# A change to a kernel

A Trainium2 kernel in raw Bass. Each change is traced through the code before it is run; then its result is given, and at the end why.

## The inputs

From the reference program:

~~~python
kernel_name = 'mk_flamingo_gated_d2_seqx_r4_e16a57'
~~~

The reference program's inputs, by name, type and shape:

~~~text
x: float32 [4, 1024, 256]
ctx_1024: float32 [4, 64, 256]
mask_Bx1x1xS2_bf1: bool [4, 1, 1, 64]
g_xattn: float32 [2]
g_ffn: float32 [2]
L0_xattn_Wq: float32 [256, 256]
L0_xattn_Wk: float32 [256, 256]
L0_xattn_Wv: float32 [256, 256]
L0_xattn_Wo: float32 [256, 256]
L0_ffn_input_ids: int32 [2, 128]
L0_ffn_gate_w: float32 [16, 256]
L0_ffn_gate_b: float32 [16]
L0_ffn_w13: float32 [16, 256, 256]
L0_ffn_w2: float32 [16, 256, 128]
L0_ffn_w13_s: float32 [256, 256]
L0_ffn_w2_s: float32 [256, 128]
L1_xattn_Wq: float32 [256, 256]
L1_xattn_Wkv: float32 [256, 512]
L1_xattn_Wout: float32 [256, 256]
L1_xattn_bout: float32 [256]
L1_ffn_weight: float32 [256, 256]
L1_ffn_ln_gamma: float32 [256]
L1_ffn_ln_beta: float32 [256]
~~~

## The kernel

This version passes the check below. Parts that the changes do not touch are left out, as marked.

~~~python
from contextlib import ExitStack
import concourse.bass as bass
from concourse import mybir
import numpy as np
ACT = mybir.ActivationFunctionType
ALU = mybir.AluOpType
AX = mybir.AxisListType
F32, F16, BF16 = mybir.dt.float32, mybir.dt.float16, mybir.dt.bfloat16
U8, U32 = mybir.dt.uint8, mybir.dt.uint32
RADD = bass.bass_isa.ReduceOp.add
RMAX = bass.bass_isa.ReduceOp.max
P = 128
B, L, D = 4, 1024, 256
CTX = 64
H, DH = 16, 16
KH = D // P
NT = B * L // P
CH = 512
TC = CH // P
# ... lines 20 to 24 left out
WS = 64.0
G = 4
NG = H // G
UNITS = B * NG
KEYS = CTX + L
KT = (KEYS + P - 1) // P
PARTS = 3
# ... lines 32 to 41 left out
class Ring:
# ... lines 43 to 46 left out
        self.by = [e for _, e in products]
# ... lines 48 to 51 left out
    def full(self, c, name):
        return c * len(self.names) + self.full_before + self.names.index(name) + 1
    def moved(self, c, name):
        at = self.names.index(name)
        e = self.by[at]
        return e, c * self.by.count(e) + self.moved_before[e] + self.by[:at + 1].count(e)
    def free(self, c, name):
        at = self.names.index(name)
# ... lines 60 to 64 left out
def hold(eng, sem, n, tick):
    eng.wait_ge(sem, n)
    eng.sem_inc(tick, 1)
class Order:
    def __init__(self, eng, sem, base):
        self.eng, self.sem, self.base, self.n = eng, sem, base, 0
    def mark(self, ins):
        self.n += 1
        ins.then_inc(self.sem, 1)
    def wait(self):
        self.eng.wait_ge(self.sem, self.base + self.n)
    def hold(self, tick):
        hold(self.eng, self.sem, self.base + self.n, tick)
def flamingo(nc, x, ctxT, mask, g_xattn, g_ffn, wqT0, wkT0, wvT0, woT0, gwT, gb, w13T, w2T, w13sT, w2sT,
             wq1, wkv1, wout1, bout1, wf, gamma1, beta1, out):
    q_parts = nc.dram_tensor("q_parts", [B, KH, 2, PARTS, G * DH, L], BF16, kind="Internal").ap()
    k_parts = nc.dram_tensor("k_parts", [B, KH, 2, PARTS, G * DH, KEYS], BF16, kind="Internal").ap()
    v_parts = nc.dram_tensor("v_parts", [UNITS, P, KT * G * 32], F32, kind="Internal").ap()
    with ExitStack() as ctx:
        def sb(name, shape, dt):
            return ctx.enter_context(nc.sbuf_tensor(name, shape, dt))
        ps = ctx.enter_context(nc.psum_tensor("ps", [P, 8, 512], F32))
        x_sb = sb("x_sb", [P, NT, D], F32)
        region0 = sb("region0", [P, NT * D], F32)
        region1 = sb("region1", [P, 13568], F32)
        region2 = sb("region2", [P, 13312], F32)
        small = sb("small", [P, 6656], F32)
        at = {}
        def view(region, name, shape, dt):
            size = 1
            for s in shape[1:]:
                size *= s
            words = size * mybir.dt.size(dt) // 4
            off = at.get(region.name, 0)
            at[region.name] = off + words
            assert off + words <= region.shape[1], (name, off + words)
            v = region[0:shape[0], off:off + words]
            if dt != F32:
                v = v.bitcast(dt)
            if len(shape) > 2:
                names = "abcd"[:len(shape) - 1]
                v = v.rearrange(f"p ({' '.join(names)}) -> p {' '.join(names)}",
                                **dict(zip(names[1:], shape[2:])))
            return v
        def reset(*regions):
            for r in regions:
                at[r.name] = 0
        s_tick = ctx.enter_context(nc.semaphore("tick"))
# ... lines 113 to 125 left out
        def tile_of(t):
            return x_sb[:, bass.ds(t, 1), :].rearrange("p a d -> p (a d)")
        LN_MARKS = 2
        def ln_vector(eng, order, c, eps, s_var, s_rstd, s_xn, free=None, dst=xn):
            for j in range(TC):
                ins = eng.bn_stats(stats[:, j, :], tile_of(c * TC + j))
            order.mark(ins)
            order.hold(s_tick)
            for j in range(TC):
                ins = eng.bn_aggr(mv[:, j, :], stats[:, j, :])
            order.mark(ins)
# ... lines 137 to 141 left out
            for j in range(TC):
                eng.tensor_scalar(dst[:, j, :], tile_of(c * TC + j), mv[:, j, 0:1], rstd[:, j:j + 1],
                                  ALU.subtract, ALU.mult).then_inc(s_xn, 1)
# ... lines 145 to 147 left out
        class Pe:
# ... lines 149 to 153 left out
            def wait_free(self, c, name):
                e, n = self.ring.free(c, name)
                self.eng.wait_ge(self.moved_sems[e], n)
# ... lines 157 to 159 left out
            def full(self, ins):
                ins.then_inc(self.full_sem, 1)
            def transpose_chunk(self, c, names, s_xn):
                for kh, name in enumerate(names):
# ... lines 164 to 169 left out
                    self.full(ins)
        def credit(ins, sem, n=1):
            ins.then_inc(sem, n)
        reset(region1, region2, small)
        kbd = view(region1, "kbd", [P, KH, B, 512], F32)
        prob = view(region1, "prob", [P, TC, H * CTX], F32)
        probT = view(region1, "probT", [P, H // 2, CH], F32)
        vbd = view(region1, "vbd", [P, B, H // 2 * 32], F32)
# ... lines 178 to 183 left out
        small_base = at["small"]
# ... lines 185 to 193 left out
        STAGES = 4
        stage = view(region0, "stage", [P, STAGES + 1, 3 * D], F32)
        with ExitStack() as sc:
            def sem(name):
                return sc.enter_context(nc.semaphore("p_" + name))
# ... lines 199 to 203 left out
            def _(sp):
                for dst, src in ((ctxT_sb, ctxT), (wkT_sb, wkT0), (wvT_sb, wvT0), (wqT_sb, wqT0), (woT_sb, woT0),
                                 (wf_sb[:], wf)):
                    sp.dma_start(dst, src.rearrange("(k p) n -> p k n", p=P)).then_inc(s_in, 16)
                sp.dma_start(mrow[0:1, :], mask.rearrange("b s -> (b s)").unsqueeze(0)).then_inc(s_in, 16)
                sp.wait_ge(s_in, 7 * 16)
# ... lines 210 to 257 left out
            def _(dve):
                order = Order(dve, s_self, 0)
                order.mark(nc.vector.memset(maskb[:], 0.0))
                dve.wait_ge(s_gate, 5 * 16 + 1)
                order.mark(nc.vector.tensor_scalar(boutb[:], boutb[:], tg[:, 1:2], None, ALU.mult))
                nc.vector.tensor_scalar(tgw[:], tg[:, 2:3], 1.0 / WS, None, ALU.mult)
                dve.wait_ge(s_in, 7 * 16)
                order.mark(nc.vector.tensor_scalar(mneg[0:1, :], mrow[0:1, :], -1.0, 3.0e38, ALU.add, ALU.mult))
                order.wait()
                order.mark(nc.vector.tensor_scalar(mneg[0:1, :], mneg[0:1, :], 10.0, None, ALU.mult))
# ... lines 268 to 272 left out
                order.mark(nc.vector.tensor_copy(kT_sb[:], ps[:, 0:KH, 0:B * CTX]))
                order.wait()
                dve.wait_ge(s_const, 1)
                for m in range(KH):
                    for j in range(8):
                        nc.vector.tensor_scalar(kbd[:, m, :, j * CTX:(j + 1) * CTX],
                                                kT_sb[:, m, :].rearrange("p (b k) -> p b k", b=B),
                                                bd[:, j:j + 1], None, ALU.mult)
                dve.wait_ge(s_v, B)
                for b in range(B):
                    for dup in range(2):
                        r = slice(64 * dup, 64 * dup + CTX)
# ... lines 285 to 287 left out
        at["small"] = small_base
# ... lines 289 to 295 left out
        junk = view(small, "junk", [P, 4], F32)
        with ExitStack() as sc:
            def sem(name):
                return sc.enter_context(nc.semaphore("a_" + name))
            queries = [("x0", "act"), ("x1", "act"), ("q0", "act"), ("q1", "act")]
            rest = [(f"pt{a}", "act") for a in range(8)] + [("oT0", "act"), ("oT1", "act"), ("o0", "dve"), ("o1", "dve")]
            CHUNKS, OF_ACT, OF_DVE = 2 * B, 14, 2
            ring_first = Ring(queries)
            ring = Ring(queries + rest, before=(4, 4, 0))
            ring_last = Ring(rest, before=(4 + (CHUNKS - 1) * 16, 4 + (CHUNKS - 1) * OF_ACT, (CHUNKS - 1) * OF_DVE))
            s_full, s_act, s_dve = sem("bank_full"), sem("act_moved"), sem("dve_moved")
            s_var, s_rstd, s_xn = sem("var"), sem("rstd"), sem("xn")
            s_scores, s_shift, s_exp, s_rsum, s_prob = (sem("scores"), sem("shifted"), sem("exp"), sem("rsum"), sem("prob"))
            s_self, s_vcur = sem("self"), sem("vcur")
            s_stage, s_high, s_staged = [sem(f"stage{i}") for i in range(STAGES + 1)], sem("high"), sem("staged")
# ... lines 311 to 314 left out
            def packed(t, k):
                return t[:, bass.ds(k, 1), :].rearrange("p a n -> p (a n)")
            @block.sync
            def _(sp):
                def load(at_, w13, w2):
                    sp.dma_start(stage[:, at_, 0:2 * D].rearrange("p (k n) -> p k n", k=KH),
                                 w13.rearrange("(k p) n -> p k n", p=P)).then_inc(s_stage[at_], 16)
                    sp.dma_start(stage[:, at_, 2 * D:3 * D], w2).then_inc(s_stage[at_], 16)
                load(STAGES, w13sT, w2sT)
                with sp.Fori(0, E // STAGES) as b:
                    for at_ in range(STAGES):
                        e = b * STAGES + at_
                        sp.wait_ge(s_staged, e + 1)
                        load(at_, w13T[:, bass.ds(e, 1), :].rearrange("p a n -> p (a n)"),
                             w2T[:, bass.ds(e, 1), :].rearrange("p a n -> p (a n)"))
# ... lines 330 to 335 left out
            def _(pool):
                def normalise(c):
                    for j in range(TC):
                        pool.wait_ge(s_rsum, c * TC + j + 1)
                        pr = prob[:, j, :].rearrange("p (h k) -> p h k", k=CTX)
                        nc.gpsimd.tensor_tensor(pr, pr, rsum[:, j, :].unsqueeze(2).to_broadcast([P, H, CTX]),
                                                ALU.mult).then_inc(s_prob, 1)
                def body(c, h, b, b_next, more):
                    if h == 0:
                        pool.wait_ge(s_act, c * OF_ACT + 4 + CREDIT)
                        nc.gpsimd.tensor_copy(vcur[:], vbd[:, bass.ds(b, 1), :].rearrange("p a n -> p (a n)")).then_inc(s_vcur, 1)
# ... lines 347 to 354 left out
            def _(act):
                credit(nc.scalar.activation(junk[:, 1:2], half[:, 0:1], ACT.Copy), s_act, CREDIT)
                def high(k, at_, n):
                    act.wait_ge(s_stage[at_], n * 32)
                    nc.scalar.activation(packed(w13h, k), stage[:, at_, 0:2 * D], ACT.Copy, scale=WS)
                    nc.scalar.activation(packed(w2h, k), stage[:, at_, 2 * D:3 * D], ACT.Copy, scale=WS).then_inc(s_high, 1)
                def move(rg, c, name, dst):
                    act.wait_ge(s_full, rg.full(c, name))
# ... lines 363 to 371 left out
                def move_probs(rg, c):
                    for a in range(8):
                        move(rg, c, f"pt{a}", probT[:, a, :])
# ... lines 375 to 377 left out
                def body(c, h, b, b_next, more):
                    move_queries(ring, c)
                    for expert in experts_beside(h, b):
                        high(*expert)
# ... lines 382 to 389 left out
                high(*SHARED)
                chunks(act, body)
                for expert in experts_beside(1, B - 1):
                    high(*expert)
# ... lines 394 to 396 left out
            def _(dve):
                credit(nc.vector.memset(junk[:, 2:3], 0.0), s_dve, CREDIT)
                credit(nc.vector.memset(junk[:, 3:4], 0.0), s_shift, 2)
                credit(nc.vector.memset(junk[:, 0:1], 0.0), s_staged, STAGES)
                def low(k, signal=True):
                    at_ = k[1]
                    dve.wait_ge(s_high, k[0] + 1)
                    nc.vector.scalar_tensor_tensor(out=packed(w13l, k[0]), in0=stage[:, at_, 0:2 * D], scalar=WS,
                                                   in1=packed(w13h, k[0]), op0=ALU.mult, op1=ALU.subtract)
                    ins = nc.vector.scalar_tensor_tensor(out=packed(w2l, k[0]), in0=stage[:, at_, 2 * D:3 * D], scalar=WS,
                                                         in1=packed(w2h, k[0]), op0=ALU.mult, op1=ALU.subtract)
                    if signal:
                        ins.then_inc(s_staged, 1)
                def shift(c, j, order):
# ... lines 411 to 413 left out
                    order.mark(nc.vector.tensor_reduce(nmx[:, j, :], s3, AX.X, ALU.max, negate=True))
# ... lines 415 to 418 left out
                def row_sum(c, j, order):
                    dve.wait_ge(s_exp, c * TC + j + 1)
                    order.mark(nc.vector.tensor_reduce(sums[:, j, :], prob[:, j, :].rearrange("p (h k) -> p h k", k=CTX),
# ... lines 422 to 424 left out
                def add(rg, period, c):
                    for k in range(2):
                        dve.wait_ge(s_full, rg.full(period, f"o{k}"))
                        xt = x_sb[:, bass.ds(c * TC + 2 * k, 2), :].rearrange("p t d -> p (t d)")
                        nc.vector.scalar_tensor_tensor(out=xt, in0=ps[:, rg.bank(f"o{k}"), :], scalar=tg[:, 0:1],
                                                       in1=xt, op0=ALU.mult, op1=ALU.add).then_inc(s_dve, 1)
# ... lines 431 to 439 left out
                def body(c, h, b, b_next, more):
                    order = Order(dve, s_self, c * EACH + FIRST)
                    if more:
                        ln_vector(nc.vector, order, c + 2, 1e-5, s_var, s_rstd, s_xn, free=(s_full, ring.full(c, "x1")))
# ... lines 444 to 448 left out
                ln_vector(nc.vector, order, 1, 1e-5, s_var, s_rstd, s_xn, free=(s_full, ring_first.full(0, "x1")))
# ... lines 450 to 457 left out
            def _(eng):
                sems = (s_full, s_act, s_dve)
                pe_first, pe, pe_last = (Pe(nc.tensor, rg, sems) for rg in (ring_first, ring, ring_last))
                def queries_of(pe, period, c):
                    for kh in range(KH):
# ... lines 463 to 468 left out
                        pe.full(ins)
                    for m in range(KH):
# ... lines 471 to 476 left out
                        pe.full(ins)
                def scores(c, b, j):
                    eng.wait_ge(s_shift, c * TC + j + 1)
                    for m in range(KH):
                        o = ps[:, 2 * (j % 2) + m, :]
                        nc.tensor.matmul(o, onesb[:], maskb[:, bass.ds(b, 1), :].rearrange("p a n -> p (a n)"),
                                         start=True, stop=False)
                        ins = nc.tensor.matmul(o, qT[:, m, j * P:(j + 1) * P],
                                               kbd[:, m, bass.ds(b, 1), :].rearrange("p a n -> p (a n)"),
                                               start=False, stop=True)
                    ins.then_inc(s_scores, 1)
                def transposed_probs(pe, period, c):
# ... lines 489 to 505 stand in the diff
                    for m in range(KH):
                        pe.wait_free(period, f"oT{m}")
                        pe.wait_moved(period, f"pt{4 * m + 3}")
                        for j in range(4):
                            a = 4 * m + j
                            ins = nc.tensor.matmul(pe.slot(f"oT{m}")[32 * j:32 * j + 32, :], vcur[:, a * 32:(a + 1) * 32],
                                                   probT[:, a, :], start=True, stop=True)
                        pe.full(ins)
                def outputs(pe, period):
                    pe.wait_moved(period, "oT1")
                    for k in range(2):
                        pe.wait_free(period, f"o{k}")
# ... lines 518 to 522 left out
                        pe.full(ins)
# ... lines 524 to 543 left out
        reset(region1, small)
        selE = view(region1, "selE", [P, E, P], BF16)
        s_buf = view(region1, "s_buf", [P, 2, CH], F32)
        t_buf = view(region1, "t_buf", [P, 2, CH], F32)
        h_buf = view(region1, "h_buf", [P, 2, CH], F32)
        hh = view(region1, "hh", [P, 2, CH], F16)
        hl = view(region1, "hl", [P, 2, CH], F16)
        zeros = view(region1, "zeros", [P, CH], BF16)
        xh = view(region1, "xh", [P, KH, 2 * CH], F16)
        xl = view(region1, "xl", [P, KH, 2 * CH], F16)
        cT = view(region1, "cT", [P, 2 * CH], BF16)
# ... lines 555 to 573 left out
        cparts = view(small, "cparts", [P, PARTS * E], BF16)
        junk = view(small, "junk", [P, 4], F32)
# ... lines 576 to 578 left out
        ct_early, ct_ps = (ps[0:PARTS * E, bank, D + 2 * E:D + 2 * E + P // 2].bitcast(BF16) for bank in (0, 3))
        with ExitStack() as sc:
            def sem(name):
                return sc.enter_context(nc.semaphore("e_" + name))
# ... lines 583 to 592 left out
            def slot(f):
                return bass.ds((f % (2 * TC)) * P, P)
# ... lines 595 to 603 left out
            def _(sp):
                sp.dma_start(gw_sb[:], gwT.rearrange("(k p) n -> p k n", p=P)).then_inc(s_in, 16)
                sp.dma_start(gbb[:], gb.partition_broadcast(P)).then_inc(s_in, 16)
                sp.wait_ge(s_in, 32)
            @block.gpsimd
            def _(pool):
# ... lines 610 to 615 left out
                for part in range(PARTS):
                    pool.wait_ge(s_const, 3 + part)
                    nc.gpsimd.affine_select(out=selE[:], in_=selE[:], compare_op=ALU.not_equal, fill=1.0, base=-E * part,
# ... lines 619 to 625 left out
            def _(act):
                act.wait_ge(s_const, 6)
                credit(nc.scalar.activation(junk[:, 1:2], half[:, 0:1], ACT.Copy), s_cT, 1)
                def high(f):
                    act.wait_ge(s_xT, f + 1)
                    nc.scalar.activation(xh[:, :, slot(f)], xT_ps, ACT.Copy).then_inc(s_xh, 1)
                def move_comb(f, src=ct_ps):
                    act.wait_ge(s_ct, f + 1)
                    nc.scalar.activation(cT[0:PARTS * E, slot(f)], src, ACT.Copy).then_inc(s_cT, 1)
                def silu(c, k, par):
                    act.wait_ge(s_gu, c * NE + k + 1)
                    nc.scalar.activation(s_buf[:, par, :], ps[:, 4 + 2 * par, :], ACT.Silu, scale=1.0 / WS).then_inc(s_silu, 1)
                def tile(f, begins, finishes):
                    if begins:
                        high(f)
                    if finishes:
                        move_comb(f - 1, ct_early)
                def chunk(c, route):
                    silu(c, 0, 0)
                    with act.Fori(0, TC) as t:
                        f, k = (c + 1) * TC + t, PER * t + 1
                        silu(c, k, 1)
                        if route:
                            high(f)
# ... lines 650 to 655 left out
            def _(dve):
                credit(nc.vector.memset(junk[:, 3:4], 0.0), s_yread, 1)
                credit(nc.vector.memset(junk[:, 2:3], 0.0), s_t, 1)
                dve.wait_ge(s_in, 32)
                dve.wait_ge(s_const, 6)
                nc.vector.tensor_scalar(gwh[:], gw_sb[:], WS, None, ALU.mult).then_inc(s_gw, 1)
                dve.wait_ge(s_gw, 1)
                nc.vector.scalar_tensor_tensor(out=gwl[:], in0=gw_sb[:], scalar=WS, in1=gwh[:], op0=ALU.mult,
                                               op1=ALU.subtract).then_inc(s_gw, 1)
                def norm(f):
                    order = Order(dve, s_norm, f * 2)
                    order.mark(nc.vector.bn_stats(stats[:, 0, :], tile_of(f)))
                    order.hold(s_tick)
                    order.mark(nc.vector.bn_aggr(mv[:, 0, :], stats[:, 0, :]))
# ... lines 670 to 672 left out
                    nc.vector.tensor_scalar(xn[:, 0, :], tile_of(f), mv[:, 0, 0:1], rstd[:, 0:1],
                                            ALU.subtract, ALU.mult).then_inc(s_xn, 1)
# ... lines 675 to 677 left out
                def negate(f):
                    dve.wait_ge(s_lg, f + 1)
                    nc.vector.tensor_scalar(nlg[:], lg_ps, -1.0 / WS, None, ALU.mult).then_inc(s_nlg, 1)
                def choose(f):
                    order = Order(dve, s_front, f * FRONT)
                    def step(ins):
                        order.mark(ins)
# ... lines 685 to 688 left out
                    order.mark(nc.vector.tensor_tensor(biased[:], sg[:], gbb[:], ALU.add))
                    order.hold(s_tick)
                    order.mark(nc.vector.max(top[:], biased[:]))
                    order.hold(s_tick)
# ... lines 693 to 697 left out
                def weigh(f):
                    order = Order(dve, s_front, f * FRONT + CHOOSE)
                    def step(ins):
                        order.mark(ins)
                        order.wait()
                    step(nc.vector.tensor_reduce(chosen[:], eq[:].rearrange("p r e -> p e r"), AX.X, ALU.add))
                    step(nc.vector.tensor_tensor(comb[:], chosen[:], sg[:], ALU.mult))
                    step(nc.vector.tensor_reduce(csum[:, 0:1], comb[:], AX.X, ALU.add))
                    step(nc.vector.reciprocal(csum[:, 1:2], csum[:, 0:1]))
                    step(nc.vector.tensor_scalar(comb[:], comb[:], csum[:, 1:2], ROUTE_SCALE, ALU.mult, ALU.mult))
# ... lines 708 to 713 left out
                def hidden(c, k, par):
# ... lines 715 to 717 left out
                    if not (isinstance(k, int) and k == 0):
                        t = t_buf[:, par, :]
                        nc.vector.tensor_tensor(t, ps[:, CB, :], s_buf[:, par, :], ALU.mult).then_inc(s_t, 1)
                        dve.wait_ge(s_t, c * E + k + 1)
                    order.mark(nc.vector.scalar_tensor_tensor(out=h_buf[:, par, :], in0=ps[:, 5 + 2 * par, :],
                                                              scalar=1.0 / WS, in1=t, op0=ALU.mult, op1=ALU.mult))
                    order.wait()
                    order.mark(nc.vector.tensor_copy(hh[:, par, :], h_buf[:, par, :]))
# ... lines 726 to 736 left out
                def chunk(c, route):
# ... lines 738 to 745 left out
                    xt = x_sb[:, bass.ds(c * TC, TC), :].rearrange("p t d -> p (t d)")
                    nc.vector.scalar_tensor_tensor(out=xt, in0=ps[:, 0:2, :].rearrange("p a n -> p (a n)"), scalar=tgw[:, 0:1],
                                                   in1=xt, op0=ALU.mult, op1=ALU.add).then_inc(s_yread, 1)
                chunks(dve, tile, chunk)
            @block.tensor
            def _(pe):
# ... lines 752 to 766 left out
                def comb_transposed(f, dst=ct_ps):
                    hold(pe, s_cp, f + 1, s_tick)
                    nc.tensor.transpose(dst, cparts[:], identb[:]).then_inc(s_ct, 1)
                def gate_up(c, k, par):
                    def w(t, kh, half_):
                        return t[:, bass.ds(k, 1), kh * D + half_ * P:kh * D + half_ * P + P].rearrange("p a n -> p (a n)")
                    cols = bass.ds((c % 2) * CH, CH)
                    for half_ in range(2):
                        o = ps[:, 4 + 2 * par + half_, :]
                        n = 0
                        for kh in range(KH):
                            for wt, xt in ((w13h, xh), (w13h, xl), (w13l, xh)):
                                ins = nc.tensor.matmul(o, w(wt, kh, half_), xt[:, kh, cols], start=n == 0, stop=n == 5)
                                n += 1
                    if not (isinstance(k, int) and k == 0):
                        pe.wait_ge(s_t, c * E + k)
                        ins = nc.tensor.matmul(ps[:, CB, :], selE[:, bass.ds(k - 1, 1), :].rearrange("p a n -> p (a n)"),
                                               cT[:, cols], start=True, stop=True)
                    ins.then_inc(s_gu, 1)
                def down(c, k, par, last=False):
                    pe.wait_ge(s_h, c * NE + k + 1)
                    for j in range(TC):
                        o = ps[:, j // 2, (j % 2) * D:(j % 2 + 1) * D]
                        for n, (ht, wt) in enumerate(((hh, w2h), (hh, w2l), (hl, w2h))):
                            ins = nc.tensor.matmul(o, ht[:, par, j * P:(j + 1) * P],
                                                   wt[:, bass.ds(k, 1), :].rearrange("p a n -> p (a n)"),
# ... lines 793 to 803 left out
                def chunk(c, route):
# ... lines 805 to 809 left out
                    with pe.Fori(0, TC) as t:
                        f, k = (c + 1) * TC + t, PER * t + 1
                        for i in range(PER):
                            gate_up(c, k + i, (1 + i) % 2)
                            if i == 1 and route:
                                logits(f)
                            down(c, k + i - 1, i % 2)
                            if i == 0 and route:
                                pe.wait_ge(s_cT, f + 1)
                                transposes(f)
                            if i == PER - 1 and route:
                                comb_transposed(f)
# ... lines 822 to 829 stand in the diff
        wout_sb = view(region2, "wout", [P, KH, D], F32)
        region2_base = at["region2"]
        w_sb = view(region2, "w", [P, KH, 3 * D], F32)
        wh = view(region2, "wh", [P, KH, 3 * D], F16)
        wl = view(region2, "wl", [P, KH, 3 * D], F16)
        c_sb = view(region2, "c", [P, KH, B * CTX], F32)
        ch = view(region2, "ch", [P, KH, B * CTX], F16)
        cl = view(region2, "cl", [P, KH, B * CTX], F16)
        rest = view(small, "rest", [P, 2, CH], F32)
        xn_halves = (xn, view(small, "xn_half1", [P, TC, D], F32))
        junk = view(small, "junk", [P, 4], F32)
        KCH = ((0, CH), (CH, CH), (2 * CH, CTX))
        VT = ((0, 2), (2, 2), (4, 2), (6, 1), (7, 1), (8, 1))
        with ExitStack() as sc:
            def sem(name):
                return sc.enter_context(nc.semaphore("r_" + name))
            QN = [f"q{m}{h}" for h in range(2) for m in range(KH)]
            KN = [f"k{m}{n}" for n in range(3) for m in range(KH)]
            ring = Ring([(f"x{k}{h}", "dve") for h in range(2) for k in range(KH)] + [(n, "dve") for n in QN + KN] +
                        [(f"v{n}", "act") for n in range(len(VT))])
            N_ACT, N_SPLIT = len(VT), len(QN + KN)
# ... lines 851 to 880 stand in the diff
                def context(b):
                    pool.wait_ge(s_act, b * N_ACT + CREDIT)
                    nc.gpsimd.tensor_copy(xch[:, :, 0:CTX], ch[:, :, bass.ds(b * CTX, CTX)])
                    nc.gpsimd.tensor_copy(xcl[:, :, 0:CTX], cl[:, :, bass.ds(b * CTX, CTX)]).then_inc(s_ctx, 1)
                for h in range(2):
                    ln_pool(nc.gpsimd, h, s_var, s_rstd)
                pool.wait_ge(s_wsplit, 1)
                with pool.Fori(0, B - 1) as b:
                    context(b)
                    for h in range(2):
                        ln_pool(nc.gpsimd, (b + 1) * 2 + h, s_var, s_rstd)
                context(B - 1)
            @block.scalar
            def _(act):
                credit(nc.scalar.activation(junk[:, 1:2], half[:, 0:1], ACT.Copy), s_act, CREDIT)
                act.wait_ge(s_const, 2)
                act.wait_ge(s_in, 4 * 16)
                nc.scalar.activation(wh[:], w_sb[:], ACT.Copy, scale=WS)
                nc.scalar.activation(ch[:], c_sb[:], ACT.Copy).then_inc(s_whigh, 1)
                with act.Fori(0, B) as b:
                    for h in range(2):
                        for k in range(KH):
# ... lines 903 to 915 stand in the diff
                        nc.scalar.activation(vs[0:rows, t0:t0 + nt, :, 0:DH],
                                             ps[0:rows, ring.bank(f"v{n}"), 0:nt * D].rearrange("p (t h d) -> p t h d", t=nt, d=DH),
                                             ACT.Copy, scale=1.0 / WS).then_inc(s_act, 1)
            @block.vector
            def _(dve):
                credit(nc.vector.memset(junk[:, 2:3], 0.0), s_dve, CREDIT)
                def batch(b, more):
                    order = Order(dve, s_self, b * SELF + 2 * LN_MARKS)
                    for h in range(2):
                        for k in range(KH):
                            dve.wait_ge(s_xhigh, b * 2 * KH + h * KH + k + 1)
                            cols = slice(CTX + h * CH, CTX + (h + 1) * CH)
                            nc.vector.tensor_tensor(xcl[:, k, cols], ps[:, ring.bank(f"x{k}{h}"), :], xch[:, k, cols],
                                                    ALU.subtract).then_inc(s_dve, 1)
# ... lines 930 to 944 stand in the diff
                            ln_vector(nc.vector, order, (b + 1) * 2 + h, 1e-5, s_var, s_rstd, s_xn, dst=xn_halves[h])
                    assert not more or order.n == SELF
                order = Order(dve, s_self, 0)
                for h in range(2):
                    ln_vector(nc.vector, order, h, 1e-5, s_var, s_rstd, s_xn, dst=xn_halves[h])
                dve.wait_ge(s_whigh, 1)
                nc.vector.scalar_tensor_tensor(out=wl[:], in0=w_sb[:], scalar=WS, in1=wh[:], op0=ALU.mult, op1=ALU.subtract)
                nc.vector.tensor_tensor(cl[:], c_sb[:], ch[:], ALU.subtract).then_inc(s_wsplit, 1)
                with dve.Fori(0, B - 1) as b:
                    batch(b, True)
                batch(B - 1, False)
            @block.tensor
            def _(eng):
                pe = Pe(nc.tensor, ring, (s_full, s_act, s_dve))
                with eng.Fori(0, B) as b:
                    for h in range(2):
                        for k in range(KH):
# ... lines 962 to 967 left out
                            pe.full(ins)
                    pe.wait_moved(b, "x11")
                    eng.wait_ge(s_wsplit, 1)
                    for name in QN + KN:
                        m, n = int(name[1]), int(name[2])
                        off, size = KCH[n]
# ... lines 974 to 976 left out
                        w0, x0 = (0, CTX + off) if name[0] == "q" else (D, off)
                        n = 0
                        for kh in range(KH):
                            for wt, xt in ((wh, xch), (wh, xcl), (wl, xch)):
                                ins = nc.tensor.matmul(pe.slot(name)[:, 0:size], wt[:, kh, w0 + m * P:w0 + (m + 1) * P],
                                                       xt[:, kh, x0:x0 + size], start=n == 0, stop=n == 5)
                                n += 1
                        pe.full(ins)
                    for n, (t0, nt) in enumerate(VT):
                        pe.wait_free(b, f"v{n}")
                        for t in range(t0, t0 + nt):
                            rows = min(P, KEYS - t * P)
# ... lines 989 to 995 left out
                        pe.full(ins)
        reset(region1, small)
        at["region2"] = region2_base
        at["region0"] = 0
        o_norm = view(region0, "o_norm", [P, UNITS, L // P, G * DH], F32)
        NBUF = 3
        qa = view(region1, "qa", [P, NBUF, G, L], BF16)
        ka = view(region1, "ka", [P, NBUF, G, KEYS], BF16)
        vg = view(region2, "vg", [P, NBUF, KT * G * 32], F32)
        pT = view(region2, "pT", [P, 2, G, CH], F32)
        oTs = view(small, "oTs", [P, L], F32)
        mTs = view(small, "mTs", [PARTS * G, L], BF16)
        diag = view(small, "diag", [P, G * P], BF16)
        nmp = view(small, "nmp", [P, L // P, G, 3], F32)
        nm = view(small, "nm", [P, L // P, G], F32)
        nrest = view(small, "nrest", [P, L // P, G], F32)
        mparts = view(small, "mparts", [P, L // P, PARTS * G], BF16)
        rc = view(small, "rc", [P, 2, TC * G], F32)
        junk = view(small, "junk", [P, 4], F32)
        S_BANKS, O_BANK = (0, 1, 6), 7
        FREE = len(S_BANKS)
        MR = STACK + PARTS
        S_SHARE, MT_SHARE = 0.86, 0.94
        s_list = []
        for qt in range(L // P):
            n = CTX + qt * P
            if n * G <= CH:
                s_list.append((qt, 0, G, 0, n, 1))
            elif n * 2 <= CH:
                s_list += [(qt, h, 2, 0, n, 1) for h in (0, 2)]
            elif n <= CH:
                s_list += [(qt, h, 1, 0, n, 1) for h in range(G)]
            else:
                s_list += [(qt, h, 1, i * n // 2, n // 2, 1 + i) for h in range(G) for i in range(2)]
            s_list.append((qt, 0, G, n, P, 0))
# ... lines 1031 to 1069 left out
        with ExitStack() as sc:
            def sem(name):
                return sc.enter_context(nc.semaphore("c_" + name))
# ... lines 1073 to 1088 left out
            def _(sp):
                def load(v, buf):
                    for slot in range(6):
                        r = slice(slot * DH, (slot + 1) * DH)
                        for dst, dram, part in ((qa, q_parts, Q_SLOTS[slot]), (ka, k_parts, K_SLOTS[slot])):
                            src = dram.rearrange("b k a c r n -> (b k a) c r n")[bass.ds(v, 1), part]
                            sp.dma_start(dst[r, buf], src.rearrange("x (h d) n -> d (x h) n", d=DH)).then_inc(s_load[buf], 16)
                    sp.dma_start(vg[:, buf], v_parts[bass.ds(v, 1)].rearrange("x p n -> p (x n)")).then_inc(s_load[buf], 16)
                def maxima(n_read, buf):
                    sp.wait_ge(s_sread, n_read)
                    sp.dma_start(qa[STACK:MR, buf], mTs[:, :]).then_inc(s_mrow, 16)
# ... lines 1100 to 1103 left out
                def body(u, r, load_too):
                    if load_too:
                        sp.wait_ge(s_pv, u * len(steps) + 2)
                        load(u + 2, (r + 2) % NBUF)
                    maxima(u * N_RING + N_FIRST + FREE + mt_at, (r + 1) % NBUF)
                with sp.Fori(0, TRIPLES - 1) as i:
# ... lines 1110 to 1114 left out
            def _(pool):
                credit(nc.gpsimd.memset(junk[:, 0:1], 0.0), s_pv, 2)
                nc.gpsimd.memset(diag[:], 0.0).then_inc(s_const, 1)
                pool.wait_ge(s_const, 2)
                nc.gpsimd.affine_select(out=diag[:], in_=diag[:], compare_op=ALU.is_ge, fill=-BIG, base=0,
                                        pattern=[[0, G], [-1, P]], channel_multiplier=1).then_inc(s_const, 1)
                with pool.Fori(0, 2 * B) as c:
                    xt = x_sb[:, bass.ds(c * TC, TC), :]
                    nc.gpsimd.tensor_tensor(xt, xt, boutb[:].unsqueeze(1).to_broadcast([P, TC, D]), ALU.add)
                def body(u, r, i):
                    n = 0
                    for k, (hf, kt, q0, nq, on_diag) in enumerate(steps):
# ... lines 1127 to 1129 left out
                        hold(pool, s_exp, u * len(t_list) + 2 + last + 1, s_tick)
                        rows = min(P, KEYS - kt * P)
# ... lines 1132 to 1134 left out
                        nc.gpsimd.affine_select(out=t, in_=t, compare_op=ALU.is_ge, fill=0.0, base=r0,
                                                pattern=[[0, G], [1, w]], channel_multiplier=-1).then_inc(s_diag, 1)
# ... lines 1137 to 1139 left out
            def _(act):
                credit(nc.scalar.activation(junk[:, 1:2], half[:, 0:1], ACT.Copy), s_exp, 2)
                credit(nc.scalar.activation(junk[:, 3:4], half[:, 0:1], ACT.Copy), s_omoved, 1)
# ... lines 1143 to 1145 left out
                def body(u, r, i):
                    for n, (k, h0) in enumerate(t_list):
# ... lines 1148 to 1150 left out
                        rows = min(P, KEYS - kt * P)
# ... lines 1152 to 1164 left out
            def _(dve):
                credit(nc.vector.memset(junk[:, 2:3], 0.0), s_sread, FREE)
                nc.vector.memset(ka[STACK:MR], 1.0).then_inc(s_const, 1)
                def consume(base, marks, items, u, first=N_FIRST):
                    order = Order(dve, s_self, marks)
                    n = 0
                    for kind, i in items:
# ... lines 1172 to 1175 left out
                        if kind == "S":
# ... lines 1177 to 1180 left out
                            if i == len(s_list) - 1:
                                dve.wait_ge(s_sread, base + n + 1 + FREE)
                                nc.vector.tensor_reduce(nm[:, 0:4], nmp[:, 0:4, :, 0:2], AX.X, ALU.max, negate=True)
                                order.mark(nc.vector.tensor_reduce(nm[:, 4:8], nmp[:, 4:8, :, :], AX.X, ALU.max, negate=True))
                                order.wait()
                                order.mark(nc.vector.tensor_copy(mparts[:, :, 0:G], nm[:]))
                                order.wait()
                                order.mark(nc.vector.tensor_tensor(nrest[:], nm[:], mparts[:, :, 0:G], ALU.subtract))
                                order.wait()
                                order.mark(nc.vector.tensor_copy(mparts[:, :, G:2 * G], nrest[:]))
                                order.wait()
                                nc.vector.tensor_tensor(mparts[:, :, 2 * G:3 * G], nrest[:], mparts[:, :, G:2 * G],
                                                        ALU.subtract).then_inc(s_mp, 1)
                        elif kind == "mT":
                            nc.vector.tensor_copy(mTs[:, :], bank[0:PARTS * G, :].bitcast(BF16)).then_inc(s_sread, 1)
                        else:
                            o3 = bank.rearrange("p (t c) -> p t c", c=32)
                            order.mark(nc.vector.reciprocal(rc[:, i], o3[:, :, DH]))
                            order.wait()
                            nc.vector.tensor_tensor(
                                o_norm[:, bass.ds(u, 1), 4 * i:4 * i + 4, :].rearrange("p a t (h d) -> p (a t h) d", d=DH),
                                o3[:, :, 0:DH], rc[:, i].unsqueeze(2).to_broadcast([P, TC * G, DH]),
                                ALU.mult).then_inc(s_sread, 1)
# ... lines 1204 to 1211 left out
            def _(pe):
                def run(items, base, u, buf, third, nxt, first=N_FIRST):
                    n = 0
                    for kind, i in items:
# ... lines 1216 to 1231 left out
                        elif kind == "mT":
                            pe.wait_ge(s_mp, 1 if u is None else u + 2)
                            for qt in range(L // P):
                                ins = nc.tensor.transpose(bank[0:PARTS * G, qt * P // 2:(qt + 1) * P // 2].bitcast(BF16),
# ... lines 1236 to 1243 left out
                        elif kind == "T":
                            k, h0 = t_list[i]
                            hf, kt, q0, nq, _ = steps[k]
                            rows = min(P, KEYS - kt * P)
# ... lines 1248 to 1250 left out
                            for h in range(2 if nq > CH // 2 else G):
# ... lines 1252 to 1258 left out
                        else:
                            k = i
                            hf, kt, q0, nq, on_diag = steps[k]
                            rows = min(P, KEYS - kt * P)
# ... lines 1263 to 1265 left out
                            if on_diag:
                                hold(pe, s_diag, u * n_diag + sum(st[4] for st in steps[:k + 1]), s_tick)
                            else:
                                pe.wait_ge(s_exp, u * len(t_list) + 2 + last + 1)
                            for h in range(G):
                                ins = nc.tensor.matmul(ps[32 * h:32 * h + 32, O_BANK, q0 - hf * CH:q0 - hf * CH + nq],
                                                       vg[0:rows, buf, (kt * G + h) * 32:(kt * G + h + 1) * 32],
# ... lines 1273 to 1286 left out
        reset(region1, small)
        xgT = view(region1, "xgT", [P, KH, B * L], F32)
# ... lines 1289 to 1291 left out
        junk = view(small, "junk", [P, 4], F32)
        with ExitStack() as sc:
            def sem(name):
                return sc.enter_context(nc.semaphore("o_" + name))
# ... lines 1296 to 1316 left out
            def _(act):
                credit(nc.scalar.activation(junk[:, 1:2], half[:, 0:1], ACT.Copy), s_act, CREDIT)
                def gather(b, h):
                    nc.scalar.activation(onc[:].rearrange("p t (g c) -> p g t c", g=NG),
                                         o_norm[:, bass.ds(b * NG, NG), TC * h:TC * h + TC, :], ACT.Copy).then_inc(s_onc, 1)
                def move_w(rg, period, h):
                    for k in range(KH):
                        act.wait_ge(s_full, rg.full(period, f"w{k}{h}"))
                        nc.scalar.activation(onT[:, k, :], ps[:, rg.bank(f"w{k}{h}"), :], ACT.Copy).then_inc(s_act, 1)
                def move_x(rg, period, names, c):
                    for k, name in enumerate(names):
                        act.wait_ge(s_full, rg.full(period, name))
                        nc.scalar.activation(xgT[:, k, bass.ds(c * CH, CH)], ps[:, rg.bank(name), :], ACT.Identity,
# ... lines 1330 to 1341 left out
            def _(dve):
                credit(nc.vector.memset(junk[:, 2:3], 0.0), s_dve, CREDIT)
                def add(rg, period, h, c):
                    for k in range(2):
                        dve.wait_ge(s_full, rg.full(period, f"o{k}{h}"))
                        xt = x_sb[:, bass.ds(c * TC + 2 * k, 2), :].rearrange("p t d -> p (t d)")
                        nc.vector.scalar_tensor_tensor(out=xt, in0=ps[:, rg.bank(f"o{k}{h}"), :], scalar=tg[:, 1:2],
                                                       in1=xt, op0=ALU.mult, op1=ALU.add).then_inc(s_dve, 1)
                    hold(dve, s_dve, rg.moved(period, f"o1{h}")[1], s_tick)
                def largest(rg, period, name, c):
                    dve.wait_ge(s_act, rg.moved(period, name)[1])
                    nc.vector.tensor_reduce(gmx[:, bass.ds(c, 1)], xgT[:, :, bass.ds(c * CH, CH)], AX.XY, ALU.max,
# ... lines 1354 to 1356 left out
                def body(rg, period, h, c, more):
                    add(rg, period, h, c + 1)
                    ln_vector(nc.vector, Order(dve, s_self, (c + 1) * LN_MARKS), c + 1, 1e-3, s_var, s_rstd, s_xn,
                              free=(s_full, rg.full(period, f"x1{h}")))
# ... lines 1361 to 1402 left out
        with ExitStack() as sc:
            def sem(name):
                return sc.enter_context(nc.semaphore("f_" + name))
            s_self, s_part, s_all, s_xq, s_y, s_added, s_out = (sem("self"), sem("part"), sem("all"), sem("xq"), sem("y"),
# ... lines 1407 to 1414 left out
            def _(dve):
# ... lines 1416 to 1442 left out
                def add(c, h):
                    dve.wait_ge(s_y, c + 1)
                    xt = x_sb[:, bass.ds(c * TC, TC), :].rearrange("p t d -> p (t d)")
                    nc.vector.scalar_tensor_tensor(out=xt, in0=ps[:, 2 * h:2 * h + 2, :].rearrange("p a n -> p (a n)"),
                                                   scalar=sc1[:, 6:7], in1=xt, op0=ALU.mult, op1=ALU.add).then_inc(s_added, 1)
# ... lines 1448 to 1469 left out
            def _(sp):
                with sp.Fori(0, 2 * B) as c:
                    sp.wait_ge(s_added, c + 1)
                    sp.dma_start(out[bass.ds(c * CH, CH), :].rearrange("(t p) d -> p t d", p=P),
                                 x_sb[:, bass.ds(c * TC, TC), :]).then_inc(s_out, 16)
                sp.wait_ge(s_out, 2 * B * 16)
# ... lines 1476 to 1482 left out
    ins = {
        "x": a["x"].reshape(B * L, D),
        "ctxT": t(a["ctx_1024"].reshape(B * CTX, D)),
        "mask": a["mask_Bx1x1xS2_bf1"].reshape(B, CTX).view(np.uint8),
        "g_xattn": a["g_xattn"], "g_ffn": a["g_ffn"],
        "wqT0": t(a["L0_xattn_Wq"]), "wkT0": t(a["L0_xattn_Wk"]), "wvT0": t(a["L0_xattn_Wv"]), "woT0": t(a["L0_xattn_Wo"]),
# ... lines 1489 to 1504 left out
~~~

## The check

Each version is built for the chip and then run in the instruction-level simulator with its race detector on. The run must end, and the outputs must be finite and agree with the reference within bounds. A version can fail by a data race, a semaphore race, a deadlock, NaN or inf, wrong values, a read of memory that it has not written, or a refusal by the build. The simulator fills memory that was never written with NaN and refuses most reads of bytes that still belong to an earlier tile. The race detector takes semaphore waits and drains, with what follows from them, as order. Queue order serves between TensorE's matmuls and transposes, except in the row-tile case below; on another engine it does not order a compute instruction's write after an earlier compute instruction's read, whatever the distance. It also counts as data races, when nothing orders them, two engines on one PSUM bank and 32-partition quadrant, reads included; two matmuls from different row tiles of one tiling mode into one bank and quadrant; and two Pool instructions in which different Q7 cores both read or both write the same 16 partitions, the cores being counted from each operand's start partition. A wait on an engine's compute instruction covers its earlier compute instructions. Most reads of SBUF or PSUM bytes last written under another tensor's name are refused, padding included.

## Change 1, to the kernel above

~~~diff
--- before.py
+++ after.py
@@ -489,17 +489,11 @@
                     def transpose(a, j):
                         return nc.tensor.transpose(pe.slot(f"pt{a}")[:, j * P:(j + 1) * P],
                                                    prob[:, j, a * P:(a + 1) * P], ident[:])
-                    for a in range(4):
-                        pe.wait_free(period, f"pt{a}")
-                    for j in range(TC):
-                        eng.wait_ge(s_prob, c * TC + j + 1)
-                        for a in range(4):
-                            ins = transpose(a, j)
-                            if j == TC - 1:
-                                pe.full(ins)
-                    for a in range(4, 8):
+                    for a in range(8):
                         pe.wait_free(period, f"pt{a}")
                         for j in range(TC):
+                            if a == 0:
+                                eng.wait_ge(s_prob, c * TC + j + 1)
                             ins = transpose(a, j)
                         pe.full(ins)
                 def values(pe, period):
@@ -822,8 +816,9 @@
                     down(c, E, 0, last=True).then_inc(s_y, 1)
                 chunks(pe, tile, chunk)
         reset(region1, region2, small)
-        qp = view(region1, "qp", [P, PARTS, KH, L], BF16)
-        kp = view(region1, "kp", [P, PARTS, KH, KEYS], BF16)
+        at["region0"] = 0
+        qp = view(region0, "qp", [P, 2 * PARTS, KH, L], BF16)
+        kp = view(region1, "kp", [P, 2 * PARTS, KH, KEYS], BF16)
         vs = view(region1, "vs", [P, KT, H, 32], F32)
         xch = view(region1, "xch", [P, KH, KEYS], F16)
         xcl = view(region1, "xcl", [P, KH, KEYS], F16)
@@ -851,30 +846,37 @@
             s_full, s_act, s_dve = sem("bank_full"), sem("act_moved"), sem("dve_moved")
             s_var, s_rstd, s_xn = sem("var"), sem("rstd"), sem("xn")
             s_in, s_ctx, s_const, s_self = sem("in"), sem("ctx"), sem("const"), sem("self")
-            s_high, s_parts, s_stored = sem("high"), sem("parts"), sem("stored")
+            s_high, s_parts, s_pstored, s_vstored = sem("high"), sem("parts"), sem("parts_stored"), sem("values_stored")
             s_whigh, s_wsplit, s_xhigh = sem("weights_high"), sem("weights_split"), sem("x_high")
             SELF = 2 * LN_MARKS + N_SPLIT
-            STORES = 2 * 2 * PARTS + NG
+            P_STORES, V_STORES = 2 * 2 * PARTS * 16, NG * 16
+            def part_of(name, b, part, m, cols):
+                t = qp if name[0] == "q" else kp
+                return t[:, bass.ds((b % 2) * PARTS + part, 1), m, cols].rearrange("p x n -> p (x n)")
             block = sc.enter_context(nc.Block())
             @block.sync
             def _(sp):
                 for dst, src in ((w_sb[:, :, 0:D], wq1), (w_sb[:, :, D:3 * D], wkv1), (c_sb, ctxT), (wout_sb, wout1)):
                     sp.dma_start(dst, src.rearrange("(k p) n -> p k n", p=P)).then_inc(s_in, 16)
                 with sp.Fori(0, B) as b:
-                    sp.wait_ge(s_parts, (b + 1) * N_SPLIT)
+                    hold(sp, s_parts, (b + 1) * N_SPLIT, s_tick)
+                    hold(sp, s_pstored, (b + 1) * P_STORES + 1, s_tick)
                     for parts, dram in ((qp, q_parts), (kp, k_parts)):
                         for part in range(PARTS):
                             for a in range(2):
                                 sp.dma_start(dram[bass.ds(b, 1), :, a, part].rearrange("x k r n -> r (x k) n"),
-                                             parts[64 * a:64 * a + 64, part, :, :]).then_inc(s_stored, 16)
+                                             parts[64 * a:64 * a + 64, bass.ds((b % 2) * PARTS + part, 1), :, :]
+                                             .rearrange("r x k n -> r (x k) n")).then_inc(s_pstored, 16)
                     sp.wait_ge(s_act, (b + 1) * N_ACT + CREDIT)
                     for g in range(NG):
                         sp.dma_start(v_parts[bass.ds(b * NG + g, 1), :, :].rearrange("x p n -> p (x n)"),
-                                     vs[:, :, G * g:G * g + G, :]).then_inc(s_stored, 16)
-                sp.wait_ge(s_stored, B * STORES * 16 + 1)
+                                     vs[:, :, G * g:G * g + G, :]).then_inc(s_vstored, 16)
+                sp.wait_ge(s_pstored, (B + 1) * P_STORES + 1)
+                sp.wait_ge(s_vstored, B * V_STORES + 1)
             @block.gpsimd
             def _(pool):
-                credit(nc.gpsimd.memset(junk[:, 0:1], 0.0), s_stored, 1)
+                credit(nc.gpsimd.memset(junk[:, 0:1], 0.0), s_vstored, 1)
+                credit(nc.gpsimd.memset(junk[:, 3:4], 0.0), s_pstored, P_STORES + 1)
                 nc.gpsimd.memset(vs[:, KT - 1], 0.0).then_inc(s_const, 1)
                 pool.wait_ge(s_const, 1)
                 nc.gpsimd.memset(vs[:, :, :, DH:32], 1.0).then_inc(s_const, 1)
@@ -903,13 +905,14 @@
                             act.wait_ge(s_full, ring.full(b, f"x{k}{h}"))
                             nc.scalar.activation(xch[:, k, CTX + h * CH:CTX + (h + 1) * CH], ps[:, ring.bank(f"x{k}{h}"), :],
                                                  ACT.Copy).then_inc(s_xhigh, 1)
-                    act.wait_ge(s_stored, b * STORES * 16 + 1)
+                    act.wait_ge(s_pstored, b * P_STORES + 1)
                     for name in QN + KN:
                         m, n = int(name[1]), int(name[2])
                         off, size = KCH[n]
                         act.wait_ge(s_full, ring.full(b, name))
-                        nc.scalar.activation((qp if name[0] == "q" else kp)[:, 0, m, off:off + size],
+                        nc.scalar.activation(part_of(name, b, 0, m, slice(off, off + size)),
                                              ps[:, ring.bank(name), 0:size], ACT.Copy, scale=1.0 / WS).then_inc(s_high, 1)
+                    act.wait_ge(s_vstored, b * V_STORES + 1)
                     for n, (t0, nt) in enumerate(VT):
                         rows = P if t0 < KT - 1 else KEYS - (KT - 1) * P
                         act.wait_ge(s_full, ring.full(b, f"v{n}"))
@@ -930,15 +933,15 @@
                     for i, name in enumerate(QN + KN):
                         m, n = int(name[1]), int(name[2])
                         off, size = KCH[n]
-                        parts = (qp if name[0] == "q" else kp)[:, :, m, off:off + size]
+                        parts = [part_of(name, b, part, m, slice(off, off + size)) for part in range(PARTS)]
                         dve.wait_ge(s_high, b * N_SPLIT + i + 1)
                         nc.vector.scalar_tensor_tensor(out=rest[:, i % 2, 0:size], in0=ps[:, ring.bank(name), 0:size],
-                                                       scalar=1.0 / WS, in1=parts[:, 0], op0=ALU.mult,
+                                                       scalar=1.0 / WS, in1=parts[0], op0=ALU.mult,
                                                        op1=ALU.subtract).then_inc(s_dve, 1)
                         dve.wait_ge(s_dve, ring.moved(b, name)[1])
-                        order.mark(nc.vector.tensor_copy(parts[:, 1], rest[:, i % 2, 0:size]))
+                        order.mark(nc.vector.tensor_copy(parts[1], rest[:, i % 2, 0:size]))
                         order.wait()
-                        nc.vector.tensor_tensor(parts[:, 2], rest[:, i % 2, 0:size], parts[:, 1],
+                        nc.vector.tensor_tensor(parts[2], rest[:, i % 2, 0:size], parts[1],
                                                 ALU.subtract).then_inc(s_parts, 1)
                     if more:
                         for h in range(2):
~~~

### Trace

1. The diff in order.
- Transposes: one loop over `a` in 0..7; the `s_prob` waits sit at `a == 0`. Touches `prob`, the `pt` slots and `s_full`.
- Views: `qp` moves to `region0` after `at["region0"] = 0`; `qp` and `kp` get `2 * PARTS` planes.
- Semaphores: `s_stored` becomes `s_pstored` and `s_vstored`; new constants; new `part_of`.
- SP: a hold on `s_parts`, a hold on `s_pstored`, store sources indexed by `b % 2`, two final waits.
- Pool: two credits, the second on `junk[:, 3:4]`.
- ACT: waits `s_pstored` before the Q/K copies and `s_vstored` before the V copies.
- DVE: `parts` is a list of three slices from `part_of`.

2. Does any transpose lose its wait on `prob`? For `a == 0` the queue waits `s_prob >= c*TC + j + 1` for j = 0..3: with c = 0 the values are 1, 2, 3, 4. Transposes for a = 1..7 follow on the same engine queue, so all four values have been seen. Each `pe.wait_free(period, f"pt{a}")` still precedes the first write of its slot. `pe.full(ins)` still fires once per name, pt0 to pt7 in order, so `full` keeps its numbers, and pt7 still comes after the last read of `prob`. Could filling pt0 alone stall a cycle? `move_probs` drains in the order 0..7, and filling now happens in that order too; pt4 waits on older moves, as it did. Closed.

3. Space. `qp` is 6*2*1024 bf16 = 12288 elements = 6144 words; `region0` has 32*256 = 8192. In `region1`, `kp` is 6*2*1088/2 = 6528 words, `vs` 9*16*32 = 4608, `xch` and `xcl` 1088 each. The total is 13312 words, or 53248 bytes, against 13568 words, or 54272 bytes. The views that follow go to `region2` and `small`. It fits by 1024 bytes.

4. Is something live in `region0` during this phase? `stage` was for the expert loads: ACT waits on `s_stage`, then `low` consumes it, in an earlier block. The hidden declarations might have placed `xn` or the statistics there. `xn` is the default argument of `ln_vector`, so it is declared early, and the output phase normalises into it while `gather` still reads `o_norm`. `o_norm` is 16*8*64 = 8192 words from offset 0, all of `region0`. So `xn`, `stats`, `mv` and `rstd` cannot sit there. The views printed for this phase are otherwise in `region1`, `region2` and `small`. Stage's old bytes carry the same tensor name, and every `qp` element is rewritten before its store: `QN` covers m = 0, 1 and both halves of 512; `KN` covers 512 + 512 + 64 = 1088. No conflict.

5. Is the parts handshake exact? `P_STORES` = 2*2*3*16 = 192, which is 12 DMAs of 16. Pool credits 193 once.
- SP at b = 0 waits 193: the credit alone, before any store is issued.
- b = 1 waits 385 = 193 + 192: all of batch 0.
- b = 3 waits 769: batches 0 to 2.
- The end waits 961 = 193 + 4*192: everything.

Each wait equals all increments issued so far, so a partial count from a later batch cannot stand in. The Trainium skill's DMA page warns of exactly that substitution when two DMAs in flight share a semaphore, and the second hold prevents it across batches.

6. ACT waits `b * P_STORES + 1`.
- b = 0 needs 1 and b = 1 needs 193: the credit. Stores begin only after SP has seen the 193. Planes 0..2 and 3..5 have not been used before.
- b = 2 needs 385: can batch 1 help to reach it while batch 0 is unfinished? Batch 1 is issued only after SP itself saw 385, so no.
- b = 3 needs 577: credit plus batches 0 and 1; batch 2 is issued only after 577.

So planes 0..2 are rewritten at b = 2 after batch 0's reads, and planes 3..5 at b = 3 after batch 1's. DVE's writes of parts 1 and 2 follow `s_high`, which follows ACT's wait. That also orders the write behind the store's read.

7. Does a store see complete data? `hold(sp, s_parts, (b + 1) * N_SPLIT, s_tick)` waits for 10, 20, 30, 40. The signalling instruction is DVE's write of part 2; it covers DVE's earlier part-1 copies, and the `s_high` wait covers ACT's part 0. Nothing is missing.

8. Values. `V_STORES` = 4*16 = 64, credit 1. ACT waits 1, 65, 129, 193 before rewriting `vs`; SP issues batch b only after `s_act >= (b + 1) * N_ACT + CREDIT`, which follows that wait. The end value is 257. The former `s_stored` wait stood ahead of the Q/K copies, and those write `qp` and `kp`, not `vs`. Pool's `vs` memsets stay covered by `act.wait_ge(s_const, 2)`.

9. Could the separate waits deadlock? SP at b needs DVE's parts of b and stores of b-1, already issued. ACT's V copies at b need the value stores of b-1, issued in SP's previous trip. ACT's Q/K copies at b need parts stores of b-2. Every dependence points to earlier work; no cycle.

10. Indices and operands. `part_of` yields [P, 1, n] merged to [P, n]; the plane is at most 1*3 + 2 = 5 of 6. A register modulo inside `bass.ds` already serves `gate_up` and `slot`. DVE's final `batch(B - 1, False)` passes the integer 3, selecting planes 3..5, and ACT's and SP's b = 3 choose the same. The store source `r (x k) n` has x = 1, matching [64, 2, n] on the DRAM side; partitions remain in dim 0. bf16 SBUF outputs are legal for ACT and DVE.

11. `rest[:, i % 2]` is reused by DVE itself. The write at i+2 follows `order.wait()` at i+1, whose mark comes after the `tensor_tensor` that read the slot. Across batches, i = 9's reader is covered by the wait inside i = 0 of the next batch. `junk[:, 3:4]` is touched by Pool alone; ACT uses column 1 and DVE column 2.

12. Nothing found fails. The riskiest access is ACT's rewrite of planes 0..2 at b = 2 beside stores on a shared semaphore, and `hold(sp, s_pstored, (b + 1) * P_STORES + 1, s_tick)` closes it. Residual doubt lies in how the builder takes a credit of 193 and the extra register addresses. The forecast is that the check is passed.

Verdict before the run: it passes the check (chance of passing: 86 in 100).

### Result

The version passed the check.

## Why change 1 passed

A near version failed with a semaphore race:

~~~text
SemaphoreRace: Activation (I-3885) waits for semaphore $166 r_parts_stored >= 193, which can be met by SP (I-3631) (incremented it to 208) and also by SP (I-3756) (incremented it to 384): on hardware the wait may pass after either.
~~~

From that version to this one:

~~~diff
--- before.py
+++ after.py
@@ -860,6 +860,6 @@
                     sp.dma_start(dst, src.rearrange("(k p) n -> p k n", p=P)).then_inc(s_in, 16)
                 with sp.Fori(0, B) as b:
-                    sp.wait_ge(s_parts, (b + 1) * N_SPLIT)
-                    sp.wait_ge(s_pstored, (b + 1) * P_STORES)
+                    hold(sp, s_parts, (b + 1) * N_SPLIT, s_tick)
+                    hold(sp, s_pstored, (b + 1) * P_STORES + 1, s_tick)
                     for parts, dram in ((qp, q_parts), (kp, k_parts)):
                         for part in range(PARTS):
@@ -872,10 +872,10 @@
                         sp.dma_start(v_parts[bass.ds(b * NG + g, 1), :, :].rearrange("x p n -> p (x n)"),
                                      vs[:, :, G * g:G * g + G, :]).then_inc(s_vstored, 16)
-                sp.wait_ge(s_pstored, (B + 1) * P_STORES)
+                sp.wait_ge(s_pstored, (B + 1) * P_STORES + 1)
                 sp.wait_ge(s_vstored, B * V_STORES + 1)
             @block.gpsimd
             def _(pool):
                 credit(nc.gpsimd.memset(junk[:, 0:1], 0.0), s_vstored, 1)
-                credit(nc.gpsimd.memset(junk[:, 3:4], 0.0), s_pstored, P_STORES)
+                credit(nc.gpsimd.memset(junk[:, 3:4], 0.0), s_pstored, P_STORES + 1)
                 nc.gpsimd.memset(vs[:, KT - 1], 0.0).then_inc(s_const, 1)
                 pool.wait_ge(s_const, 1)
~~~

The easiest place to break is the start count of `s_pstored`, because ACT's `act.wait_ge(s_pstored, b * P_STORES + 1)` must not be open to an uncounted increment that is ordered neither after the wait nor after the increments it counted. With `P_STORES` = 192, the passing credit `P_STORES + 1` puts 193 on the semaphore. ACT at b = 1 needs 193, which the credit alone meets. At b = 2 it needs 385 = 193 + 192, all of batch 0; at b = 3, 577, batches 0 and 1.

In the near version the credit is 192, while ACT still waits for 193 at b = 1. The credit falls one short, so a batch 0 store must meet the wait. Each adds 16: the message's 208 is 192 + 16, and 384 is 192 + 192, after all twelve. These stores are in flight together, so which one passes 193 is open. The message shows the refusal: a wait is refused when an increment that it did not count could also meet it and is ordered neither after the wait nor after the increments that it counted. The Trainium skill's DMA page gives the ground, since stores on one semaphore finish independently.

SP's thresholds rise by the same 1, so they still mean credit plus whole batches, and SP issues batch b only after batch b-1 is complete. The two versions also differ in `hold` against `wait_ge`; no run isolates that part.

On a chip. No chip run of this version is shown, and a pass in the simulator leaves that open.

The trace in hindsight. The forecast was right. Step 6 decided it: at b = 1 it set 193 against the credit alone, exactly the wait that the near version breaks, and step 5 counted the thresholds 193, 385, 769 and 961 correctly. Step 12 singled out b = 2 and SP's `hold`; the near run failed at ACT's b = 1 wait, which the credit of 193 closes. The result settles its doubts about that credit and the register addresses. Step 4's placing of `xn` and step 2's `pt` slots rest on left-out lines.

To carry over. When DMA stores are split onto a semaphore with a starting credit, check every waiter's threshold against credit plus whole batches: a threshold one above such a sum is met by any of several stores in flight.
